# A change to a kernel

A Trainium2 kernel in raw Bass. Each change is traced through the code before it is run; then its result is given, and at the end why.

## The inputs

The reference program's inputs, by name, type and shape:

~~~text
L0_attn_x: float32 [16, 512, 256]
L0_attn_w_qkv: float32 [768, 256]
L0_attn_b_qkv: float32 [768]
L0_attn_w_proj: float32 [256, 256]
L0_attn_b_proj: float32 [256]
L0_attn_pos_independent: float32 [64, 2]
L0_ffn_kernel: bfloat16 [256, 256]
L0_ffn_input_scale: float32 [1]
L0_ffn_kernel_scale: float32 [1]
L0_ffn_bias: bfloat16 [256]
~~~

## The kernel

This version passes the check below. Parts that the changes do not touch are left out, as marked.

~~~python
import itertools
from contextlib import ExitStack
import numpy as np
import concourse.bass as bass
from concourse import mybir
P = 128
B, T, C = 16, 512, 256
H, HD = 16, 16
TT = T // P
CT = C // P
G = 4
HU = H // G
# ... lines 13 to 17 left out
CHUNKS = 12
ROW = G * SLOTS
WJ = [T - P * j for j in range(TT)]
LAST_SLOT = [3, 7, 11]
# ... lines 22 to 50 stand in the diff
    (PV_AT, MT_AT, QK_AT, V_AT, FF_AT, PJ_AT, [T_AT, T_AT])) for i, at in enumerate(ats))]
assert len(ORDER) % 2 == 0
MISC_BANK = {job: n % 2 for n, job in enumerate(ORDER)}
# ... lines 54 to 57 left out
E4_LEAST = 2.0 ** -6
# ... lines 59 to 63 left out
I32 = mybir.dt.int32
# ... lines 65 to 68 left out
def due(jobs, g, k, lag=0):
    return [i for i, (jg, jk) in enumerate(jobs) if SLOTS * jg + jk == SLOTS * g + k - lag]
# ... lines 71 to 78 left out
def build(nc, x, w_qkv, b_qkv, w_proj, b_proj, pos, ffn_w, s_in, s_k, ffn_b, feat_q, feat_k, out):
    with ExitStack() as ctx:
# ... lines 81 to 84 left out
        def sem(name):
            return ctx.enter_context(nc.semaphore(name))
        STK = sb("stacks", [P, PAIRS, 2, T], F32R)
        EXT = sb("low_features", [P, PAIRS // 2, 2, T], F32R)
        PROBS = sb("probs", [P, HU * (T + sum(WJ))], F32)
        X = sb("x_ring", [P, 4, TT, C], F32)
        XN = sb("xn", [P, TT, C], F32)
# ... lines 92 to 97 left out
        AS = sb("attn", [P, 2, CT, T], F32)
# ... lines 99 to 103 left out
        QZ = sb("quant_work", [P, 2, CT, T], F32)
        QT, QM = QZ[:, 0], QZ[:, 1]
        QE = XN[:, :, :].rearrange("p t c -> p (t c)").rearrange("p (a n) -> p a n", n=T)
# ... lines 107 to 113 left out
        RSTD = sb("rstd", [P, TT], F32)
# ... lines 115 to 118 left out
        WL = sb("w_qkvT_lo", [P, CT, 3 * C], F32R)
        PH = sb("w_projT_hi", [P, CT, C], F32R)
        PL = sb("w_projT_lo", [P, CT, C], F32R)
        KQ = sb("ffn_w_q", [P, CT, C], BF16)
        IDF = sb("ident_f32", [P, P], F32)
        NID = sb("neg_ident_f32", [P, P], F32)
        CMQ = sb("causal_mask_q", [P, T], BF16)
        BQ = sb("b_qkv", [P, 6], F32)
        BP = sb("b_proj", [P, C], F32)
# ... lines 128 to 134 left out
        CLO = sb("const_bias_hi", [P, 2], F32R)
        RB = QE
        slabs = PROBS[:, :].rearrange("p (s n) -> p s n", n=T)
# ... lines 138 to 144 stand in the diff
        STB = [ps(f"scoreT_{i}", [P, 512]) for i in "abc"]
        MBS = [ps("misc_a", [P, 512]), ps("misc_b", [P, 512])]
        w_loaded = sem("qk_weights_loaded")
# ... lines 148 to 150 left out
        bp_ready = sem("v_bias_projected")
        bp_made = sem("biases_added")
# ... lines 153 to 160 left out
        consts_made = sem("constants_made")
        ident_steps = sem("identity_steps")
# ... lines 163 to 166 left out
        setup_step = sem("setup_vector_steps")
# ... lines 168 to 171 left out
        kq_made = sem("ffn_weights_quantised")
# ... lines 173 to 179 left out
        xn_ready = sem("xn_ready")
        t_ready = sem("xnT_in_psum")
        xb_ready = sem("xnT_bf16_written")
        xh_ready = sem("xnT_hi_written")
# ... lines 184 to 189 stand in the diff
        s_ready = sem("scores_in_psum")
        max_done = sem("chunk_max_done")
        mh_done = sem("max_hi_written")
        mt_ready = sem("max_T_in_psum")
        mts_ready = sem("max_T_written")
# ... lines 195 to 212 left out
        qz_done = sem("quant_over_done")
        qk_magic = sem("quant_guard_done")
        qe_done = sem("quant_exponent_done")
        qm_done = sem("quant_magic_done")
# ... lines 217 to 240 left out
        def qk_part(m, part):
            at = ((Q_HI, Q_LO), (K_HI, K_LO))[m % 2][part]
            return QKP[:, m // 2, at, m % 2, :]
        def misc_of(kind, i):
            return MBS[MISC_BANK[kind, i]]
        def probs_slot(g, k):
            if k < 8:
                return probs(g, k // 4)[:, k % 4, :]
            o = 2 * HU * T + HU * WJ[1] + (WJ[2] + WJ[3]) * (k % 4)
# ... lines 250 to 252 left out
        def max_rows(g, h):
            o, u = 64 * (h % 2), (HU * g + h) // 2
# ... lines 255 to 262 stand in the diff
            held = [(s, v if isinstance(v, int) else eng.compute_val(v)) for s, v in pairs]
            eng.wait_ge(*always)
            for s, v in held:
                eng.wait_ge(s, v)
        def send_attn(eng, b, g):
            r = 64 * (g % 2)
            eng.dma_start(attn_row(b)[r:r + HU * HD, g // 2, :], OT[0:P:2, :]).then_inc(ot_stored[g % 2], 16)
            eng.dma_start(DEN[32 * g:32 * g + 32, :], OT[1:P:2 * HD, :]).then_inc(den_loaded[g % 2], 16)
        recips = nc.dram_tensor("recips", (H, T), F32, kind="Internal").ap()
        def attn_row(b):
            return AS[:, bass.ds(b % 2, 1), :, :].rearrange("p o a n -> p (o a) n")
# ... lines 274 to 277 left out
        def _(sp):
# ... lines 279 to 281 left out
            def load_stack(b, g):
                for u in (2 * g, 2 * g + 1):
                    sp.dma_start(STK[:, u, :, :].bitcast(F32), QKP[pair_rows(u), u // 4, :, :, :].bitcast(F32)) \
                        .then_inc(stack_loaded[g], 16)
            def load_max(b, g):
                sp.wait_ge(mts_ready, 4 * b + g + 1)
# ... lines 288 to 297 left out
            def spread_recips(b, last):
                if not last:
                    wait_alone(sp, (w_loaded, 16), (rc_stored, 16 * (b + 1)), (t_ready, 2 * (b + 3)))
                else:
                    sp.wait_ge(rc_stored, 16 * (b + 1))
                    sp.wait_ge(qm_done, 2 * B)
# ... lines 304 to 311 left out
            def spread_recips_of(h0, h1, count, n):
                sp.wait_ge(rc_stored, 16 * count)
                sp.wait_ge(div_done, B - 1)
                for lo in range(h0, h1, 8):
                    hi = min(lo + 8, h1)
                    r = HD * (lo % 8)
                    sp.dma_start(RB[r:r + HD * (hi - lo), lo // 8, :],
                                 recips[lo:hi, :].unsqueeze(1).broadcast_to([hi - lo, HD, T])).then_inc(n, 16)
            sp.sem_inc(out_stored, 16)
            sp.sem_inc(rb_loaded, 32)
            sp.sem_inc(stack_loaded[0], 16)
# ... lines 323 to 326 left out
            sp.dma_start(BQ[:, 4:6], b_qkv[2 * C:3 * C].rearrange("(m p) -> p m", p=P),
# ... lines 328 to 330 left out
            sp.dma_start(BP[:, :], b_proj.partition_broadcast(P)).then_inc(small_loaded, 16)
# ... lines 332 to 336 left out
            def load_low_features(g):
                for h in range(HU * g, HU * g + HU):
                    o = 64 * (h % 2)
                    sp.dma_start(EXT[o:o + 32, h // 2, :, :].bitcast(F32),
                                 ext_raw[head_rows(h), :, :, :].bitcast(F32)).then_inc(feat_loaded[g], 16)
            sp.wait_ge(feat_parts, 1)
# ... lines 343 to 352 stand in the diff
            def store_out(b):
                sp.wait_ge(out_ready, 2 * (b + 1))
                sp.dma_start(out[bass.ds(b - 1, 1), :, :].rearrange("o (t p) c -> p (o t) c", p=P),
                             x_slot(b + 3)).then_inc(out_stored, 16)
            def body(b, first, last, load):
# ... lines 358 to 363 stand in the diff
                if load:
                    if not first:
# ... lines 366 to 408 left out
        def _(pe):
            mm = nc.tensor.matmul
# ... lines 411 to 415 left out
            def misc(kind, i, b):
                n = MISC_BANK[kind, i]
                if bank_read[n]:
                    pe.wait_ge(*bank_read[n])
                bank_read[n] = done(kind, i, b)
                return MBS[n]
# ... lines 422 to 427 left out
            def job_T(b, ct):
                if ct == 0:
                    pe.wait_ge(xn_ready, TT * (b + 1))
                bank = misc("T", ct, b - 2)
                for t in range(TT):
                    last = nc.tensor.transpose(bank[:, P * t:P * t + P], XN[:, t, P * ct:P * ct + P], IDF[:, :])
                last.then_inc(t_ready, 1)
            def job_QK(b, m):
                col = P * [0, 2, 1, 3][m]
                if m == 0:
                    pe.wait_ge(xl_ready, 2 * (b + 1))
                bank = misc("QK", m, b - 1)
                split3(bank[:, :], (lambda ct: WH[:, ct, col:col + P], lambda ct: WL[:, ct, col:col + P]),
                       (lambda ct: XH[:, ct, :], lambda ct: XL[:, ct, :]), T).then_inc(qk_ready, 1)
# ... lines 442 to 447 left out
            def job_V(b, i):
                by_tokens(misc("V", i, b - 1), i, XH, XL, lambda ct: WH[:, ct, 2 * C:3 * C], lambda ct: WL[:, ct, 2 * C:3 * C]) \
                    .then_inc(v_ready, 1)
            def job_PJ(b, i):
                if i == 0:
                    pe.wait_ge(al_ready, b + 2)
                by_tokens(misc("PJ", i, b + 1), i, AH, AL, lambda ct: PH[:, ct, :], lambda ct: PL[:, ct, :]).then_inc(pj_ready, 1)
            def job_FF(b, i):
                if i == 0:
                    pe.wait_ge(xq_ready, b + 1)
                    pe.wait_ge(kq_made, 1)
# ... lines 459 to 471 left out
            def scores(b, g, c, n=None):
                early = n is not None
                n = CHUNKS * g + c if n is None else n
                rows, u = rows_of(HU * g + (c % 4 ^ 1))
                if c == 0 and not early:
                    pe.wait_ge(stack_loaded[g], 32 * (b + 1))
                if n >= 3 or not early:
                    pe.wait_ge(max_done, ROW * b + n - 2)
                o = 0
                for qt in QUERY_TILES[c]:
                    w = P * (qt + 1)
                    last = mm(SB_[n % 3][:, o:o + w], STK[rows, u, 0, P * qt:P * qt + P], STK[rows, u, 1, 0:w],
                              start=True, stop=True)
                    o += w
                    if qt == QUERY_TILES[c][-1]:
                        last.then_inc(s_ready, 1)
                    yield
            def scores_T(b, g, k, first):
                n = SLOTS * g + k
                rows, u = rows_of(HU * g + k % 4)
                if k == 0:
                    if isinstance(b, int) and b == 0 and g < 2:
                        pe.wait_ge(feat_loaded[g], 64)
                    pe.wait_ge(max_loaded[g], 64 * (b + 1))
                if n >= 3 or not first:
                    pe.wait_ge(exp_done, ROW * b + n - 2)
                tiles = [k // 4] if k < 8 else [2, 3]
                o = 0
                for j in tiles:
                    bank = STB[n % 3][:, o:o + WJ[j]]
                    o += WJ[j]
                    last = mm(bank, STK[rows, u, 1, P * j:P * j + P], STK[rows, u, 0, P * j:T], start=True, stop=(g >= 2))
                    if g < 2:
                        yield
                        last = mm(bank, EXT[rows, u, 1, P * j:P * j + P], EXT[rows, u, 0, P * j:T],
                                  start=False, stop=True)
                    if j == tiles[-1]:
                        last.then_inc(st_ready, 1)
                    yield
            def in_turn(*streams):
                streams = list(streams)
                while streams:
                    streams = [x for x in streams if next(x, streams) is not streams]
            def pv(b, g, tiles, then):
# ... lines 516 to 522 left out
                for j in tiles:
                    pe.wait_ge(mask_done, 12 * b + 3 * g + min(j, 2) + 1)
                    for i in range(HU):
                        last = mm(bank[32 * i:32 * i + 32, P * j:T],
                                  VA[:, j, HU * g + i, :, :].rearrange("p d a -> p (d a)"),
                                  probs(g, j)[:, i, :], start=(j == 0), stop=(j == TT - 1))
                    if j == 0 and then:
                        job_MT(*then)
                if TT - 1 in tiles:
# ... lines 532 to 535 left out
            def warm(n, bank):
                for _ in range(n):
                    mm(bank[:, :], CMQ[:, 0:P], CMQ[:, :], start=True, stop=True)
            pe.wait_ge(ident_steps, 5)
            warm(8, SB_[0])
            pe.wait_ge(w_loaded, 16)
            for ct in range(CT):
# ... lines 543 to 555 stand in the diff
                job_QK(0, m)
            pe.wait_ge(wv_loaded, 16)
            for ct in range(CT):
                for m in range(2):
                    last = nc.tensor.transpose(SB_[2][:, C * ct + P * m:C * ct + P * m + P],
                                               w_raw[:, 4 + m, P * ct:P * ct + P], IDF[:, :])
# ... lines 562 to 564 left out
            for ct in range(CT):
                for m in range(2):
                    last = nc.tensor.transpose(STB[ct][:, P * m:P * m + P], wp_raw[:, m, P * ct:P * ct + P], IDF[:, :])
                last.then_inc(setup_T, 1)
            for m in (2, 3):
# ... lines 570 to 591 stand in the diff
                if not first and not last:
                    for n in range(2):
                        job = [x for x in ORDER if MISC_BANK[x] == n][-1]
                        bank_read[n] = done(*job, b - 1)
                for g in range(G):
                    nb, ng = (b, g + 2) if g < 2 else (b + 1, g - 2)
# ... lines 598 to 606 stand in the diff
                        if not (first and g == 0):
                            then = None if last and g == 3 else (b, g + 1) if g < 3 else (b + 1, 0)
                            if (g, k) == PV_AT[pg]:
                                pv(pb, pg, range(1) if pg in PV_REST_AT else range(TT), None if pg in PV_REST_AT else then)
                            if pg in PV_REST_AT and (g, k) == PV_REST_AT[pg]:
# ... lines 612 to 620 stand in the diff
                            for i in due(V_AT, g, k):
                                job_V(b + 1, i)
                        for i in due(FF_AT, g, k):
                            job_FF(b, i)
                        if not first:
                            for i in due(PJ_AT, g, k):
                                job_PJ(b - 1, i)
                        if (g, k) == T_AT and more:
                            for i in range(CT):
                                job_T(b + 2, i)
# ... lines 631 to 635 left out
            pv(B - 1, 3, range(TT), None)
            banks = [STB[0], STB[1], SB_[0], SB_[1]]
# ... lines 638 to 650 left out
            for t in range(TT):
                mm(banks[t][:, 0:C], AL[:, 1, P * t:P * t + P], PH[:, 1, :], start=False, stop=True).then_inc(pj_ready, 1)
        @block.scalar
        def _(act):
            A = nc.scalar.activation
# ... lines 656 to 659 left out
            for m in range(4):
                act.dma_start(BQ[:, m:m + 1], b_qkv[P * m:P * m + P].rearrange("(j i) -> i j", j=4),
                              allow_slow_non_contiguous=True).then_inc(bq_loaded, 16)
            def V_evac(b, i):
                act.wait_ge(v_ready, 2 * b + i + 1)
                if i == 0 and not (isinstance(b, int) and b == 0):
                    act.wait_ge(va_ready, b)
                A(VS[:, 2 * i:2 * i + 2, :], misc_of("V", i)[:, :].rearrange("p (t c) -> p t c", c=C), ACT.Copy).then_inc(vs_ready, 1)
            def XH_evac(b, ct):
                act.wait_ge(t_ready, 2 * b + ct + 1)
# ... lines 670 to 680 stand in the diff
                act.wait_ge(max_done, ROW * b + CHUNKS * (g + 1))
                whole = MX[:, g % 2, 0:32].rearrange("p (h i t) -> p h i t", i=2, t=TT)[:, :, 1, :]
                both = MX[:, g % 2, :].rearrange("p (c n) -> p c n", c=2)[:, :, 0:32] \
                    .rearrange("p c (h i t) -> p c h i t", i=2, t=TT)[:, :, :, 0, :]
                A(both.bitcast(F32R), whole.unsqueeze(1).broadcast_to([P, 2, HU, TT]), ACT.Copy).then_inc(mh_done, 1)
            def max_T(b, g):
                act.wait_ge(mt_ready, 4 * b + g + 1)
                A(MTS[:, g % 2, :], misc_of("MT", (g - 1) % G)[0:HU * 2 * TT, 0:P], ACT.Copy, scale=-1.0).then_inc(mts_ready, 1)
# ... lines 689 to 695 stand in the diff
            for ct in range(CT):
                act.wait_ge(setup_T, ct + 1)
                A(WH[:, ct, 0:C], SB_[ct][:, 0:C], ACT.Copy, scale=HD ** -0.5)
                A(WH[:, ct, C:2 * C], SB_[ct][:, C:2 * C], ACT.Copy).then_inc(setup_hi, 1)
            act.wait_ge(bq_loaded, 64)
            A(BQ[:, 0:2], BQ[:, 0:2], ACT.Copy, scale=HD ** -0.5).then_inc(bq_scaled, 1)
            act.wait_ge(nmr_done, 1)
# ... lines 703 to 732 stand in the diff
                    before = (g - 1) % 2, 16 * (2 * b + (g + 1) // 2)
                    act.wait_ge(ot_stored[before[0]], before[1])
                    act.wait_ge(den_loaded[before[0]], before[1])
                A(OT[:, :], misc_of("PV", g)[:, :], ACT.Copy).then_inc(ot_ready, 1)
                if g == 3 and isinstance(b, int) and b == B - 1:
                    act.wait_ge(ot_ready, 4 * B)
                    send_attn(act, b, 3)
            def attn_hi(b, ct):
# ... lines 741 to 743 left out
                A(AH[:, ct, :], attn_row(b)[:, ct, :], ACT.Copy).then_inc(ah_ready, 1)
            def body(b, first, last, more):
                for g in range(G):
                    for k in range(SLOTS):
                        pb, pg = (b, g - 1) if g else (b - 1, 3)
                        if (g, k) == FIRST_MAX_AT if first and g == 0 else k == MAX_AT:
# ... lines 750 to 762 left out
                        w = WJ[k // 4] if k < 8 else WJ[2] + WJ[3]
                        A(probs_slot(g, k), STB[(SLOTS * g + k) % 3][:, 0:w], ACT.Exp).then_inc(exp_done, 1)
# ... lines 765 to 775 stand in the diff
                            for t in due(NORM_AT, g, k):
                                normalise(b + 2, t)
                            for i in due(XH_AT, g, k):
                                XH_evac(b + 2, i)
                                if i == 0:
                                    act.wait_ge(xy_ready, b + 1)
                                XB_evac(b + 2, i)
                        if not first:
                            for ct in due(AH_AT, g, k):
                                attn_hi(b - 1, ct)
                        for i in due(FF_OUT_AT, g, k):
                            act.wait_ge(ff_ready, 2 * b + i + 1)
                            if i == 0 and not last:
                                act.wait_ge(qz_done, b + 2)
                            A(Y1[:, 2 * i:2 * i + 2, :], misc_of("FF", i)[:, :].rearrange("p (t c) -> p t c", c=C),
                              ACT.Identity, scale=SC[:, 3:4]).then_inc(y1_ready, 1)
# ... lines 792 to 797 left out
            for ct in range(CT):
                act.wait_ge(div_done, B + ct)
                act.wait_ge(pj_ready, 2 * B)
                A(AH[:, ct, :], attn_row(B - 1)[:, ct, :], ACT.Copy).then_inc(ah_ready, 1)
        @block.vector
        def _(dve):
            V = nc.vector
            def stats(b, t):
                if t == 0:
                    dve.wait_ge(x_loaded, 16 * (b + 1))
                V.bn_stats(ST6[:, t, :], x_slot(b)[:, t, :]).then_inc(bn_done, 1)
            def aggregate(b):
                if not (isinstance(b, int) and b == 0):
                    dve.wait_ge(ve_done, b)
                    dve.wait_ge(nm_done, b)
                for t in range(TT):
# ... lines 814 to 820 stand in the diff
                bias = [0, 2, 1, 3][m]
                dve.wait_ge(qh_ready, 4 * b + m + 1)
                V.scalar_tensor_tensor(out=qk_part(m, 1), in0=misc_of("QK", m)[:, :], scalar=BQ[:, bias:bias + 1],
                                       in1=qk_part(m, 0)[:, 0, :].bitcast(F32), op0=ALU.add, op1=ALU.subtract) \
                    .then_inc(ql_ready, 1)
            def chunk_max(b, g, c, n=None):
                n, h, o = CHUNKS * g + c if n is None else n, c % 4 ^ 1, 0
                wait_alone(dve, (x_loaded, 16), (s_ready, ROW * b + n + 1))
                for qt in QUERY_TILES[c]:
                    w = P * (qt + 1)
                    bank = SB_[n % 3][:, o:o + w]
                    o += w
                    last = V.tensor_tensor_reduce(bank, bank, CMQ[:, T - w:T], 1.0, LEAST, ALU.add, ALU.max,
                                                  MX[:, g % 2, 8 * h + 4 + qt:8 * h + 5 + qt])
                last.then_inc(max_done, 1)
            def invert(b):
                for i in range(2):
                    dve.wait_ge(den_loaded[i], 32 * (b + 1))
                V.reciprocal(RDEN[:, :], DEN[:, :]).then_inc(rc_ready, 1)
            def result(b, i):
                dve.wait_ge(pj_ready, 2 * b + i + 3)
                dve.wait_ge(xy_ready, b + 1)
                xs = x_slot(b + 4)[:, 2 * i:2 * i + 2, :]
# ... lines 844 to 860 stand in the diff
                step[0] += 1
                ins.then_inc(setup_step, 1)
                dve.wait_ge(setup_step, step[0])
            dve.sem_inc(out_ready, 2)
            dve.wait_ge(ident_steps, 3)
            V.tensor_reduce(ROWC[:, :], IDF[:, :].rearrange("p (a d j) -> p d a j", d=HD, j=4)[:, 0:4, :, :], AX_XY, ALU.add) \
                .then_inc(rows_made, 1)
            for t in range(TT):
                stats(0, t)
            aggregate(0)
            dve.wait_ge(feat_raw, 48)
            q_hi, k_hi = QKP[:, 0, ROWS - 1, 0, :], QKP[:, 0, ROWS - 1, 1, :]
            V.tensor_copy(q_hi, fq_raw)
            V.tensor_copy(k_hi, fk_raw).then_inc(feat_hi, 1)
            dve.wait_ge(feat_hi, 1)
            V.tensor_tensor(ext_raw[:, 1, 0, :], fq_raw, q_hi.bitcast(F32), ALU.subtract)
            V.tensor_tensor(ext_raw[:, 0, 1, :], fk_raw, k_hi.bitcast(F32), ALU.subtract)
            V.tensor_copy(ext_raw[:, 0, 0, :], q_hi.bitcast(F32))
            V.tensor_copy(ext_raw[:, 1, 1, :], k_hi.bitcast(F32)).then_inc(feat_parts, 1)
            for ct in range(CT):
                dve.wait_ge(setup_hi, ct + 1)
                V.scalar_tensor_tensor(out=WL[:, ct, 0:C], in0=SB_[ct][:, 0:C], scalar=HD ** -0.5,
# ... lines 883 to 895 stand in the diff
                            WH[:, :, 2 * C:3 * C].bitcast(F32), ALU.subtract).then_inc(setup_lo, 1)
            for ct in range(CT):
                dve.wait_ge(setup_hi, 4 + ct)
# ... lines 899 to 936 stand in the diff
                        if not first:
                            for i in due(RESULT_AT, g, k):
# ... lines 939 to 941 left out
                        if last and (g, k) == LAST_INVERT_AT:
                            dve.wait_ge(den_loaded[0], 32 * B)
                            dve.wait_ge(den_loaded[1], 32 * B - 16)
                            V.reciprocal(RDEN[0:96, :], DEN[0:96, :]).then_inc(rc_ready, 1)
                        if more:
                            for t in due(STATS_AT, g, k):
                                stats(b + 2, t)
                            if (g, k) == AGGR_AT:
                                aggregate(b + 2)
                        if not last:
                            for part in due(MAGIC_AT, g, k):
                                quant_magic(b + 1, part)
# ... lines 954 to 960 left out
            V.reciprocal(RDEN[96:P, :], DEN[96:P, :]).then_inc(rc_ready, 1)
            for ct in range(CT):
# ... lines 963 to 967 left out
                V.tensor_tensor(at[:, ct, :], at[:, ct, :], RB[:, ct, :], ALU.mult).then_inc(div_done, 1)
                dve.wait_ge(ah_ready, 2 * (B - 1) + ct + 1)
                V.tensor_tensor(AL[:, ct, :], at[:, ct, :], AH[:, ct, :].bitcast(F32), ALU.subtract).then_inc(al_ready, 1)
            dve.wait_ge(xy_ready, B)
            for t in range(TT):
                dve.wait_ge(pj_ready, 2 * B + t + 1)
                xs = x_slot(B - 1)[:, t, :]
                V.tensor_tensor(xs, [STB[0], STB[1], SB_[0], SB_[1]][t][:, 0:C], xs, ALU.add).then_inc(out_ready, 1)
        @block.gpsimd
        def _(pool):
            GP = nc.gpsimd
            def rstd(b):
                if isinstance(b, int) and b == 0:
                    pool.wait_ge(mv_done, 4)
                else:
                    wait_alone(pool, (ident_steps, 3), (mv_done, 4 * b + 4), (nmr_done, b))
                GP.tensor_scalar(VE[:, :], MV[:, :, 1], 1.0, EPS, ALU.mult, ALU.add).then_inc(ve_done, 1)
                pool.wait_ge(ve_done, b + 1)
                GP.tensor_tensor(RSTD[:, :], VE[:, :], NH[:, :], ALU.pow).then_inc(rstd_done, 1)
                GP.tensor_scalar(NM[:, :], MV[:, :, 0], -1.0, 0.0, ALU.mult, ALU.add).then_inc(nm_done, 1)
                pool.wait_ge(nm_done, b + 1)
                pool.wait_ge(rstd_done, b + 1)
                GP.tensor_tensor(NMR[:, :], NM[:, :], RSTD[:, :], ALU.mult).then_inc(nmr_done, 1)
            def quant_scale(b):
                if isinstance(b, int) and b == 0:
                    pool.wait_ge(xb_ready, 2)
                else:
                    wait_alone(pool, (ident_steps, 3), (xb_ready, 2 * (b + 1)), (xq_ready, b))
                GP.tensor_scalar(QT, XB[:, :, :], SC[:, 2:3], 1.0, ALU.mult, ALU.mult).then_inc(qt_done, 1)
                GP.tensor_scalar(QM, XB[:, :, :], SC[:, 2:3], E4_OVER, ALU.mult, ALU.mult).then_inc(qz_done, 1)
                wait_alone(pool, (ident_steps, 3), (qz_done, b + 1))
                GP.tensor_scalar(QM, QM, 0.0, E4_MAGIC, ALU.mult, ALU.add).then_inc(qk_magic, 1)
            def quant_round(b):
                pool.wait_ge(qm_done, 2 * (b + 1))
                GP.tensor_tensor(QT, QT, QM, ALU.add).then_inc(qr_done, 1)
            def quant_write(b):
                pool.wait_ge(qr_done, b + 1)
                pool.wait_ge(ff_ready, 2 * b)
                GP.tensor_tensor(XQ[:, :, :], QT, QM, ALU.subtract).then_inc(xq_ready, 1)
            def mask(b, g, i):
                wait_alone(pool, (ident_steps, 3), (exp_done, ROW * b + SLOTS * g + LAST_SLOT[i] + 1))
# ... lines 1009 to 1013 left out
            def ffn_bias(b):
                pool.wait_ge(y1_ready, 2 * (b + 1))
                GP.tensor_tensor(Y1[:, :, :], Y1[:, :, :], BF[:, :].unsqueeze(1).broadcast_to([P, TT, C]),
                                 ALU.add).then_inc(y2_ready, 1)
            def add_ffn(b):
# ... lines 1019 to 1021 left out
                GP.tensor_tensor(xs, xs, Y1[:, :, :], ALU.add).then_inc(xy_ready, 1)
            def add_bias(b):
                pool.wait_ge(xn_ready, TT * (b + 1))
                pool.wait_ge(bp_made, 1)
# ... lines 1026 to 1028 left out
            def v_beside_ones(b, first):
                if first:
                    pool.wait_ge(vs_ready, 2)
                else:
                    wait_alone(pool, (ident_steps, 3), (vs_ready, 2 * (b + 1)), (pv_done, 4 * b))
                GP.tensor_scalar(VA[:, :, :, :, 0].rearrange("p t h d -> p (t h d)"), VS[:, :, :].rearrange("p t c -> p (t c)"),
                                 1.0, 0.0, ALU.mult, ALU.add).then_inc(va_ready, 1)
            def divide(b):
                at = attn_row(b)
                wait_alone(pool, (ident_steps, 3), (rb_loaded, 32 * (b + 2)), (ot_stored[0], 32 * (b + 1)),
                           (ot_stored[1], 32 * (b + 1)))
                GP.tensor_tensor(at, at, RB, ALU.mult).then_inc(div_done, 1)
            def attn_parts(b):
                at = attn_row(b)
                wait_alone(pool, (ident_steps, 3), (ah_ready, 2 * (b + 1)))
                GP.tensor_tensor(AL[:, :, :], at, AH[:, :, :].bitcast(F32), ALU.subtract) \
                    .then_inc(al_ready, 1)
            def const_rows():
# ... lines 1047 to 1050 left out
                GP.tensor_tensor(q, row(0, T), row(1, T), ALU.add).then_inc(const_made, 1)
                GP.tensor_tensor(CPART[:, 0, :], row(2, 2), row(3, 2), ALU.add).then_inc(cpart_step, 1)
# ... lines 1053 to 1058 left out
                GP.tensor_tensor(CPART[:, 4, :], CPART[:, 1, :], CPART[:, 0, :], ALU.add).then_inc(cpart_step, 1)
# ... lines 1060 to 1063 left out
            GP.memset(IDF[:, :], 0.0).then_inc(ident_steps, 1)
            pool.wait_ge(ident_steps, 1)
            GP.affine_select(out=IDF[:, :], in_=IDF[:, :], compare_op=ALU.not_equal, fill=1.0, base=0,
                             pattern=[[-1, P]], channel_multiplier=1).then_inc(ident_steps, 2)
            GP.memset(CMQ[:, :], 0.0).then_inc(ident_steps, 1)
            pool.wait_ge(ident_steps, 4)
            GP.affine_select(out=CMQ[:, T - P:T], in_=CMQ[:, T - P:T], compare_op=ALU.is_ge, fill=MASKED, base=0,
                             pattern=[[-1, P]], channel_multiplier=1).then_inc(ident_steps, 1)
            GP.memset(NH[:, :], -0.5).then_inc(ident_steps, 1)
            pool.wait_ge(ident_steps, 6)
            GP.memset(MX[:, :, :], 0.0).then_inc(consts_made, 1)
            GP.memset(NID[:, :], 0.0).then_inc(ident_steps, 1)
            pool.wait_ge(ident_steps, 7)
            GP.affine_select(out=NID[:, :], in_=NID[:, :], compare_op=ALU.not_equal, fill=-1.0, base=0,
                             pattern=[[-1, P]], channel_multiplier=1).then_inc(ident_steps, 1)
            GP.memset(EXT[:, :, 0, :].bitcast(F32), 0.0).then_inc(consts_made, 1)
            GP.memset(EXT[:, :, 1, :].bitcast(F32), 1.0).then_inc(consts_made, 1)
            GP.memset(HEAD[:, :], 1.0).then_inc(head_made, 1)
            rstd(0)
            for step, (sign, base) in enumerate(((1, 0), (-1, HD - 1))):
                pool.wait_ge(head_made, step + 1)
                GP.affine_select(out=HEAD[:, :], in_=HEAD[:, :], compare_op=ALU.is_ge, fill=0.0, base=base,
                                 pattern=[[-sign * HD, 2], [0, HD], [-sign * 2 * HD, 4]], channel_multiplier=sign).then_inc(head_made, 1)
# ... lines 1087 to 1092 stand in the diff
            pool.wait_ge(kq_step, 2)
            GP.tensor_scalar(km, km, 0.0, E4_MAGIC, ALU.mult, ALU.add).then_inc(kq_step, 1)
            pool.wait_ge(kq_step, 5)
            GP.tensor_tensor(kt, kt, km, ALU.add).then_inc(kq_step, 1)
# ... lines 1097 to 1104 stand in the diff
                        quant_round(b)
                    if g == 1 and not last:
                        quant_scale(b + 1)
                    if g == 2 and more:
                        rstd(b + 2)
# ... lines 1110 to 1151 left out
~~~

## The check

Each version is built for the chip and then run in the instruction-level simulator with its race detector on. The run must end, and the outputs must be finite and agree with the reference within bounds. A version can fail by a data race, a semaphore race, a deadlock, NaN or inf, wrong values, a read of memory that it has not written, or a refusal by the build. The simulator fills memory that was never written with NaN and refuses most reads of bytes that still belong to an earlier tile.

## Change 1, to the kernel above

~~~diff
--- before.py
+++ after.py
@@ -22,29 +22,26 @@
 QUERY_TILES = [(3,)] * 4 + [(2,)] * 4 + [(1, 0)] * 4
 PV_AT = [(1, 0), (2, 3), (3, 3), (0, 0)]
 PV_REST_AT = {0: (1, 3), 3: (0, 3)}
-MT_AT, FIRST_MT_AT = [(0, 3), (1, 3), (2, 3), (3, 3)], (0, 5)
+MT_AT, FIRST_MT_AT = [(0, 3), (1, 3), (2, 3), (3, 3)], (0, 2)
 QK_AT = [(0, 6), (0, 9), (1, 6), (1, 9)]
 V_AT = [(2, 6), (2, 9)]
 FF_AT = [(2, 0), (2, 0)]
 PJ_AT = [(3, 0), (3, 6)]
-T_AT, FIRST_T_AT = (3, 9), (0, 1)
+T_AT = (3, 9)
 OUT_AT = 4
-FIRST_MT_OUT_AT = (0, 6)
-MAX_AT, FIRST_MAX_AT = 2, (0, 4)
+FIRST_MT_OUT_AT = (0, 3)
+MAX_AT, FIRST_MAX_AT = 2, (0, 1)
 QK_HI_AT, QK_LO_AT = [(0, 6), (0, 9), (1, 6), (1, 9)], [(0, 7), (0, 10), (1, 7), (1, 10)]
 V_OUT_AT = [(2, 6), (2, 9)]
 AH_AT = [(2, 2), (2, 3)]
 FF_OUT_AT = [(2, 0), (2, 1)]
 RESULT_AT = [(3, 1), (3, 6)]
 NORM_AT = [(3, 1), (3, 3), (3, 4), (3, 6)]
-XH_AT, FIRST_XH_AT = [(3, 9), (3, 10)], [(0, 2), (0, 2)]
-XL_AT, FIRST_XL_AT = [(3, 9), (0, 2)], [(0, 3), (0, 3)]
+XH_AT = [(3, 9), (3, 10)]
+XL_AT = [(3, 9), (0, 2)]
 INVERT_AT, LAST_INVERT_AT = (0, 8), (3, 8)
 STATS_AT, AGGR_AT = [(1, 3), (1, 3), (1, 6), (1, 6)], (1, 7)
 MAGIC_AT = [(2, 1), (2, 2), (2, 3)]
-EARLY = 4
-FIRST_UNIT = [[(1 + n // CHUNKS, n % CHUNKS) for n in range(EARLY + a, EARLY + e)]
-              for a, e in [(2 * k, 2 * k + 2) for k in range(8)] + [(16 + k, 17 + k) for k in range(4)]]
 FIRST_CHUNKS = [0, 1, 4, 5, 8, 9, 2, 3, 6, 7, 10, 11]
 KINDS = ("PV", "MT", "QK", "V", "FF", "PJ", "T")
 ORDER = [(KINDS[kind], i) for _, kind, i in sorted((at, kind, i) for kind, ats in enumerate(
@@ -138,7 +135,8 @@
         w_raw = slabs[:, 0:3, :].rearrange("p s n -> p (s n)").rearrange("p (m c) -> p m c", c=C)
         wp_raw = AS[:, 0, 0, :].rearrange("p (b c) -> p b c", c=C)
         fq_raw, fk_raw = AS[:, 1, 0, :], AS[:, 1, 1, :]
-        kt, ke, km = QZ[:, 0, 0, :], QZ[:, 0, 1, :], QZ[:, 1, 0, :]
+        kt, ke, km = slabs[:, 4, :], slabs[:, 5, :], slabs[:, 6, :]
+        QE0 = AS[:, 1, :, :]
         kern_raw = XQ[:, 0, :].rearrange("p (a c) -> p a c", c=C)
         ext_raw = slabs[:, 8:12, :].rearrange("p (i a) n -> p i a n", a=2).bitcast(F32R)
         SB_ = [ps(f"score_{i}", [P, 512]) for i in "abc"]
@@ -184,6 +182,7 @@
         xl_ready = sem("xnT_lo_written")
         qk_ready = sem("qk_in_psum")
         qh_ready = sem("qk_hi_written")
+        qc_ready = sem("first_qk_hi_copied")
         ql_ready = sem("qk_lo_written")
         stack_loaded = [sem(f"stack{g}_loaded") for g in range(G)]
         max_loaded = [sem(f"max{g}_in_stack") for g in range(G)]
@@ -255,8 +254,8 @@
             if g < 2:
                 return EXT[o + 32:o + 34, u, 0, :].bitcast(F32)
             return STK[o + 11:o + 16:4, u, 0, :].bitcast(F32)
-        def send_max(eng, g):
-            for h in range(HU):
+        def send_max(eng, g, heads=range(HU)):
+            for h in heads:
                 eng.dma_start(max_rows(g, h), MTS[2 * TT * h:2 * TT * h + 2 * TT, g % 2, :].bitcast(F32)) \
                     .then_inc(max_loaded[g], 16)
         def wait_alone(eng, always, *pairs):
@@ -343,10 +342,12 @@
             sp.wait_ge(consts_made, 3)
             load_low_features(0)
             sp.wait_ge(ql_ready, 2)
+            sp.wait_ge(qc_ready, 2)
             for u, loaded in enumerate((first_pair, stack_loaded[0])):
                 sp.dma_start(STK[:, u, :, :].bitcast(F32), QKP[pair_rows(u), 0, :, :, :].bitcast(F32)).then_inc(loaded, 16)
             load_stack(0, 1)
             sp.wait_ge(ql_ready, 4)
+            sp.wait_ge(qc_ready, 4)
             sp.wait_ge(const_made, 2)
             load_stack(0, 2)
             load_low_features(1)
@@ -358,6 +359,9 @@
                 if not first:
                     sp.wait_ge(st_ready, ROW * b)
                 load_stack(b, 3)
+                if first:
+                    sp.wait_ge(mts_ready, 1)
+                    send_max(sp, 0, (0, 1))
                 if not first:
                     regroup(b - 1, 3, False)
                 load_max(b, 1)
@@ -543,13 +547,18 @@
                 for m in range(4):
                     last = nc.tensor.transpose(by_pairs(SB_[ct][:, P * m:P * m + P]), w_raw[:, m, P * ct:P * ct + P], IDF[:, :])
                 last.then_inc(setup_T, 1)
+            warm(7, STB[2])
+            banks = [misc("T", ct, -2) for ct in range(CT)]
+            for t in range(TT):
+                pe.wait_ge(xn_ready, t + 1)
+                for ct in range(CT):
+                    last = nc.tensor.transpose(banks[ct][:, P * t:P * t + P], XN[:, t, P * ct:P * ct + P], IDF[:, :])
+                    if t == TT - 1:
+                        last.then_inc(t_ready, 1)
             pe.wait_ge(head_made, 3)
             pe.wait_ge(feat_raw, 48)
             mm(STB[1][:, 0:2], HEAD[:, :], POS[:, 0:1].broadcast_to([P, 2]), start=True, stop=True).then_inc(csum_ready, 1)
             warm(4, STB[2])
-            for ct in range(CT):
-                job_T(0, ct)
-            warm(3, STB[2])
             pe.wait_ge(setup_lo, 2)
             for m in range(2):
                 pe.wait_ge(xb_ready, m + 1)
@@ -570,22 +579,31 @@
                 job_QK(0, m)
             pe.wait_ge(setup_lo, 5)
             pe.wait_ge(bq_scaled, 1)
-            for ct in range(CT):
-                for i, w in enumerate((PH, PL)):
-                    last = mm(STB[0][:, 0:C], BQ[:, 4 + ct:5 + ct].broadcast_to([P, P]), w[:, ct, :].bitcast(F32),
-                              start=(ct == 0 and i == 0), stop=(ct == CT - 1 and i == 1))
-            last.then_inc(bp_ready, 1)
-            for i in range(2):
-                job_V(0, i)
+            def project_bias():
+                for ct in range(CT):
+                    for i, w in enumerate((PH, PL)):
+                        last = mm(STB[0][:, 0:C], BQ[:, 4 + ct:5 + ct].broadcast_to([P, P]), w[:, ct, :].bitcast(F32),
+                                  start=(ct == 0 and i == 0), stop=(ct == CT - 1 and i == 1))
+                last.then_inc(bp_ready, 1)
             pe.wait_ge(first_pair, 16)
             for n, c in enumerate(FIRST_CHUNKS):
                 if n == CHUNKS // 2:
                     pe.wait_ge(stack_loaded[0], 32)
                 in_turn(scores(0, 0, c, n))
+                if n in (2, 4):
+                    job_V(0, n // 2 - 1)
+                elif n == 7:
+                    project_bias()
+                elif n == 9:
+                    for ct in range(CT):
+                        job_T(1, ct)
+                else:
+                    warm(1, STB[2])
             pe.wait_ge(ident_steps, 8)
             job_MT(0, 0)
-            for c in range(EARLY):
+            for c in range(CHUNKS):
                 in_turn(scores(0, 1, c))
+                warm(1, STB[2])
             pe.wait_ge(consts_made, 4)
             pe.wait_ge(bp_made, 1)
             def body(b, first, last, more):
@@ -598,9 +616,7 @@
                     ahead = not (last and g >= 2)
                     for k in range(SLOTS):
                         pb, pg = (b, g - 1) if g else (b - 1, 3)
-                        if first and g == 0:
-                            in_turn(scores_T(b, g, k, first), itertools.chain(*(scores(b, i, c) for i, c in FIRST_UNIT[k])))
-                        elif ahead:
+                        if ahead:
                             in_turn(scores_T(b, g, k, first), scores(nb, ng, k))
                         else:
                             in_turn(scores_T(b, g, k, first))
@@ -612,9 +628,6 @@
                                 pv(pb, pg, range(1, TT), then)
                         if first and (g, k) == FIRST_MT_AT:
                             job_MT(b, 1)
-                        if (g, k) == FIRST_T_AT and first:
-                            for i in range(CT):
-                                job_T(1, i)
                         if not last:
                             for i in due(QK_AT, g, k):
                                 job_QK(b + 1, i)
@@ -670,11 +683,10 @@
                 A(XH[:, ct, :], misc_of("T", ct)[:, :], ACT.Copy).then_inc(xh_ready, 1)
             def XB_evac(b, ct):
                 A(XB[:, ct, :], misc_of("T", ct)[:, :], ACT.Copy).then_inc(xb_ready, 1)
-            def QK_evac(b, m, first):
+            def QK_evac(b, m):
                 act.wait_ge(qk_ready, 4 * b + m + 1)
-                if not first:
-                    for g in ((0, 1) if m < 2 else (2, 3)):
-                        act.wait_ge(stack_loaded[g], 32 * b)
+                for g in ((0, 1) if m < 2 else (2, 3)):
+                    act.wait_ge(stack_loaded[g], 32 * b)
                 bias = [0, 2, 1, 3][m]
                 A(qk_part(m, 0), misc_of("QK", m)[:, :].unsqueeze(1).broadcast_to([P, 2, T]), ACT.Identity, bias=BQ[:, bias:bias + 1]).then_inc(qh_ready, 1)
             def max_hi(b, g):
@@ -689,7 +701,8 @@
             def normalise(b, t):
                 if t == 0:
                     act.wait_ge(t_ready, 2 * b)
-                    act.wait_ge(qm_done, 2 * b)
+                    if not (isinstance(b, int) and b == 1):
+                        act.wait_ge(qm_done, 2 * b)
                 wait_alone(act, (w_loaded, 16), (nmr_done, b + 1))
                 A(XN[:, t, :], x_slot(b)[:, t, :], ACT.Identity, scale=RSTD[:, t:t + 1], bias=NMR[:, t:t + 1]) \
                     .then_inc(xn_ready, 1)
@@ -703,30 +716,41 @@
             for t in range(TT):
                 A(XN[:, t, :], x_slot(0)[:, t, :], ACT.Identity, scale=RSTD[:, t:t + 1], bias=NMR[:, t:t + 1]) \
                     .then_inc(xn_ready, 1)
+            for ct in range(CT):
+                XH_evac(0, ct)
             act.wait_ge(csum_ready, 1)
             A(CSUM[:, :], STB[1][:, 0:2], ACT.Copy).then_inc(csum_copied, 1)
             for ct in range(CT):
-                XH_evac(0, ct)
+                act.wait_ge(xl_ready, ct + 1)
                 XB_evac(0, ct)
             act.wait_ge(bq_scaled, 1)
+            def first_QK_evac(m):
+                act.wait_ge(qk_ready, m + 1)
+                bias = [0, 2, 1, 3][m]
+                for i, ready in enumerate((qh_ready, qc_ready)):
+                    A(qk_part(m, 0)[:, i, :], misc_of("QK", m)[:, :], ACT.Identity, bias=BQ[:, bias:bias + 1]).then_inc(ready, 1)
             for m in (0, 1):
-                QK_evac(0, m, True)
+                first_QK_evac(m)
             act.wait_ge(setup_T, 3)
             A(WH[:, :, 2 * C:3 * C], SB_[2][:, :].rearrange("p (a c) -> p a c", c=C), ACT.Copy).then_inc(setup_hi, 1)
             for ct in range(CT):
                 act.wait_ge(setup_T, 4 + ct)
                 A(PH[:, ct, :], STB[ct][:, 0:C], ACT.Copy).then_inc(setup_hi, 1)
             for m in (2, 3):
-                QK_evac(0, m, True)
+                first_QK_evac(m)
+            for t in range(TT):
+                normalise(1, t)
             for i in range(2):
                 V_evac(0, i)
             max_hi(0, 0)
             max_T(0, 0)
             act.wait_ge(mts_ready, 1)
-            send_max(act, 0)
-            act.wait_ge(setup_step, 3)
-            for t in range(TT):
-                normalise(1, t)
+            send_max(act, 0, (2, 3))
+            act.wait_ge(qz_done, 1)
+            for ct in range(CT):
+                XH_evac(1, ct)
+                XB_evac(1, ct)
+            act.wait_ge(kq_made, 1)
             def out_T(b, g, skip_wait):
                 act.wait_ge(pv_done, 4 * b + g + 1)
                 if not skip_wait:
@@ -765,11 +789,8 @@
                         if first and (g, k) == FIRST_MT_OUT_AT:
                             max_T(b, 1)
                         if not last:
-                            for i in due(FIRST_XH_AT if first else [], g, k):
-                                XH_evac(1, i)
-                                XB_evac(1, i)
                             for i in due(QK_HI_AT, g, k):
-                                QK_evac(b + 1, i, False)
+                                QK_evac(b + 1, i)
                             for i in due(V_OUT_AT, g, k):
                                 V_evac(b + 1, i)
                         if more:
@@ -814,7 +835,10 @@
                     wait_alone(dve, (x_loaded, 16), (bn_done, 4 * b + t + 1))
                     V.bn_aggr(MV[:, t, :], ST6[:, t, :]).then_inc(mv_done, 1)
             def T_lo(b, ct):
-                dve.wait_ge(xb_ready, 2 * b + ct + 1)
+                if isinstance(b, int) and b == 0:
+                    dve.wait_ge(xh_ready, ct + 1)
+                else:
+                    dve.wait_ge(xb_ready, 2 * b + ct + 1)
                 V.tensor_tensor(XL[:, ct, :], misc_of("T", ct)[:, :], XH[:, ct, :].bitcast(F32), ALU.subtract) \
                     .then_inc(xl_ready, 1)
             def QK_lo(b, m):
@@ -844,17 +868,18 @@
                 V.tensor_tensor(xs, misc_of("PJ", i)[:, :].rearrange("p (t c) -> p t c", c=C), xs, ALU.add) \
                     .then_inc(out_ready, 1)
             def quant_magic(b, part):
+                exponents = QE0 if isinstance(b, int) and b == 0 else QE
                 if part == 0:
                     if isinstance(b, int) and b < 2:
                         dve.wait_ge(qk_magic, b + 1)
                     else:
                         wait_alone(dve, (x_loaded, 16), (qk_magic, b + 1), (div_done, b - 1))
-                    V.tensor_scalar(QE.bitcast(I32), QT.bitcast(I32), 0x7F800000, None, ALU.bitwise_and) \
+                    V.tensor_scalar(exponents.bitcast(I32), QT.bitcast(I32), 0x7F800000, None, ALU.bitwise_and) \
                         .then_inc(qe_done, 1)
                 else:
                     dve.wait_ge(qe_done, b + 1)
                     ct = part - 1
-                    V.scalar_tensor_tensor(out=QM[:, ct], in0=QE[:, ct], scalar=E4_LEAST, in1=QM[:, ct],
+                    V.scalar_tensor_tensor(out=QM[:, ct], in0=exponents[:, ct], scalar=E4_LEAST, in1=QM[:, ct],
                                            op0=ALU.max, op1=ALU.mult).then_inc(qm_done, 1)
             step = [0]
             def then(ins):
@@ -883,13 +908,16 @@
                                        in1=WH[:, ct, 0:C].bitcast(F32), op0=ALU.mult, op1=ALU.subtract)
                 V.tensor_tensor(WL[:, ct, C:2 * C], SB_[ct][:, C:2 * C], WH[:, ct, C:2 * C].bitcast(F32),
                                 ALU.subtract).then_inc(setup_lo, 1)
-            for ct in range(CT):
-                T_lo(0, ct)
-            QK_lo(0, 0)
             dve.wait_ge(small_loaded, 16 * 7)
             then(V.reciprocal(SC[:, 4:5], SC[:, 1:2]))
             then(V.reciprocal(SC[:, 2:3], SC[:, 0:1]))
             then(V.tensor_tensor(SC[:, 3:4], SC[:, 0:1], SC[:, 1:2], ALU.mult))
+            for ct in range(CT):
+                T_lo(0, ct)
+            for t in range(TT):
+                stats(1, t)
+            aggregate(1)
+            QK_lo(0, 0)
             QK_lo(0, 1)
             dve.wait_ge(setup_hi, 3)
             V.tensor_tensor(WL[:, :, 2 * C:3 * C], SB_[2][:, :].rearrange("p (a c) -> p a c", c=C),
@@ -899,38 +927,35 @@
                 V.tensor_tensor(PL[:, ct, :], STB[ct][:, 0:C], PH[:, ct, :].bitcast(F32), ALU.subtract) \
                     .then_inc(setup_lo, 1)
             QK_lo(0, 2)
+            quant_magic(0, 0)
+            quant_magic(0, 1)
+            QK_lo(0, 3)
+            quant_magic(0, 2)
+            dve.wait_ge(ident_steps, 5)
+            dve.wait_ge(consts_made, 1)
+            for n, c in enumerate(FIRST_CHUNKS):
+                chunk_max(0, 0, c, n)
+            dve.wait_ge(bp_ready, 1)
+            V.tensor_tensor(BP[:, :], STB[0][:, 0:C], BP[:, :], ALU.add).then_inc(bp_made, 1)
             dve.wait_ge(kq_step, 3)
             V.tensor_scalar(ke.bitcast(I32), kt.bitcast(I32), 0x7F800000, None, ALU.bitwise_and).then_inc(kq_step, 1)
             dve.wait_ge(kq_step, 4)
             V.scalar_tensor_tensor(out=km, in0=ke, scalar=E4_LEAST, in1=km, op0=ALU.max, op1=ALU.mult) \
                 .then_inc(kq_step, 1)
-            QK_lo(0, 3)
-            dve.wait_ge(ident_steps, 5)
-            dve.wait_ge(bp_ready, 1)
-            V.tensor_tensor(BP[:, :], STB[0][:, 0:C], BP[:, :], ALU.add).then_inc(bp_made, 1)
-            dve.wait_ge(consts_made, 1)
-            for n, c in enumerate(FIRST_CHUNKS):
-                chunk_max(0, 0, c, n)
-            for t in range(TT):
-                stats(1, t)
-            aggregate(1)
-            for c in range(EARLY):
+            for c in range(CHUNKS):
                 chunk_max(0, 1, c)
-            for part in range(3):
-                quant_magic(0, part)
+                if c in (6, 8):
+                    T_lo(1, c // 2 - 3)
             def body(b, first, last, more):
                 for g in range(G):
                     nb, ng = (b, g + 2) if g < 2 else (b + 1, g - 2)
                     ahead = not (last and g >= 2)
                     for k in range(SLOTS):
-                        if first and g == 0:
-                            for i, c in FIRST_UNIT[k]:
-                                chunk_max(b, i, c)
-                        elif ahead:
+                        if ahead:
                             chunk_max(nb, ng, k)
                         if not last:
-                            for i in due(FIRST_XL_AT if first and g == 0 else XL_AT, g, k):
-                                if g < 3 or more:
+                            for i in due(XL_AT, g, k):
+                                if not (first and g == 0) and (g < 3 or more):
                                     T_lo(b + 1 if g < 3 else b + 2, i)
                             for i in due(QK_LO_AT, g, k):
                                 QK_lo(b + 1, i)
@@ -1087,6 +1112,9 @@
             GP.memset(VA[:, :, :, :, 1].rearrange("p t h d -> p (t h d)"), 1.0).then_inc(consts_made, 1)
             const_rows()
             pool.wait_ge(setup_step, 3)
+            quant_scale(0)
+            pool.wait_ge(xn_ready, TT)
+            rstd(1)
             kr = XQ[:, 0, :]
             GP.tensor_scalar(kt, kr, SC[:, 4:5], 1.0, ALU.mult, ALU.mult).then_inc(kq_step, 1)
             GP.tensor_scalar(km, kr, SC[:, 4:5], E4_OVER, ALU.mult, ALU.mult).then_inc(kq_step, 1)
@@ -1097,8 +1125,6 @@
             pool.wait_ge(kq_step, 6)
             GP.tensor_tensor(KQ[:, :, :].rearrange("p a c -> p (a c)"), kt, km, ALU.subtract).then_inc(kq_made, 1)
             pool.wait_ge(kq_made, 1)
-            quant_scale(0)
-            rstd(1)
             def body(b, first, last, more):
                 for g in range(G):
                     if g == 0:
~~~

### Trace

1. The hunks in order.
- Constants: `FIRST_MT_AT` becomes (0, 2), `FIRST_MT_OUT_AT` (0, 3), `FIRST_MAX_AT` (0, 1); `FIRST_T_AT`, `FIRST_XH_AT`, `FIRST_XL_AT`, `EARLY` and `FIRST_UNIT` go.
- `kt, ke, km` move to slabs 4, 5, 6 of `PROBS`; `QE0 = AS[:, 1]` is new.
- `qc_ready` is new; `send_max` takes heads; SP waits on `qc_ready` and sends heads 0 and 1.
- PE setup: T(0) runs token by token; V(0), the bias projection and T(1) move into the first-chunk loop, before `job_MT(0, 0)`; all 12 chunks of unit 1 follow it.
- PE body: the special first unit and its T(1) go.
- ACT: `first_QK_evac` makes two copies; `normalise(1)` comes early; `XH_evac(1)`/`XB_evac(1)` follow `max_T(0, 0)` and `send_max`.
- DVE: `T_lo(0)` waits on `xh_ready`; stats(1) and quant_magic(0) come early; `T_lo(1)` sits inside the unit-1 chunk loop.
- Pool: `quant_scale(0)` and `rstd(1)` move before the weight quantisation.

2. Do the new homes of `kt, ke, km` meet live data? `w_raw` covers slabs 0 to 2 and `ext_raw` slabs 8 to 11, so 4 to 6 are free of both. The exps write PROBS later, and ACT first passes `act.wait_ge(kq_made, 1)`. The last reader is the Pool subtraction that increments `kq_made`. Closed.

3. Is `QE0` safe over `fq_raw`/`fk_raw`? Both are read in printed DVE code before quant_magic(0, 0). Its write waits for `qk_magic` 1, which Pool gives after `const_rows()`, whose body is partly left out. Reads happen there, if at all, before that increment. Skipping `qm_done` in `normalise(1)` fits, because quantisation 0 no longer uses XN.

4. T(0): ACT reads bank ct for XH, DVE waits `xh_ready, ct + 1`, ACT then waits `xl_ready, ct + 1` for XB, and PE waits `xb_ready, m + 1`. The three readers of one bank are serial. `quant_scale(0)` waits `xb_ready` 2, after all of this. Nothing wrong there.

5. The two-copy QK evacuation. ACT copy i=0 increments `qh_ready`; copy i=1 reads the same bank again and increments `qc_ready`. DVE's `QK_lo(0, m)` waits only `qh_ready`, so ACT and DVE may read one bank together. The Trainium skill's PSUM page says any two of the three engines on one bank and quadrant at once collide, reads included. SP's STK loads are covered by `sp.wait_ge(qc_ready, 2)` and 4. For PE's reuse of bank 0 by QK(0, 2), the only printed wait that could help is the one from `done("QK", 0, -1)`. That body is left out, but it is unchanged and cannot name the new `qc_ready`. If it names `ql_ready`, copy i=1 of m=0 is not ordered before that write. In time, the ACT copy starts with the DVE op and probably ends about when it does. This is an open hazard, possible on the PE side.

6. Misc banks. Sorting the jobs by time, then kind, gives: PV3 0, MT0 1, QK0 0, QK1 1, PV0 0, MT1 1, QK2 0, QK3 1, FF0 0, FF1 1, PV1 0, MT2 1, V0 0, V1 1, PJ0 0, PV2 1, MT3 0, PJ1 1, T0 0, T1 1. Twenty jobs, even, so the assert holds. `max_T(0, 0)` reads `misc_of("MT", (g - 1) % G)`, which is MT3, bank 0.

7. PE setup by hand. In the first-chunk loop n=2 writes V0 to bank 0 and n=4 writes V1 to bank 1. n=7 projects the bias. n=9 runs `job_T(1, 0)` to bank 0 and `job_T(1, 1)` to bank 1. These need `xn_ready` 8, which `normalise(1)` gives early on ACT, after `nmr_done` 2 from Pool's `rstd(1)` and DVE's aggregate(1). They also need the V banks read; V_evac(0) comes on ACT before `max_hi`. No cycle to this point.

8. Next on PE is `job_MT(0, 0)`, into bank 0, which holds T(1, 0). When is T(1, 0) read? On ACT the order is
`max_hi(0, 0)`, `max_T(0, 0)`, `act.wait_ge(mts_ready, 1)`, `send_max(act, 0, (2, 3))`, `act.wait_ge(qz_done, 1)`, then `XH_evac(1, ct)`. And `max_T` begins with `act.wait_ge(mt_ready, 4 * b + g + 1)`, that is `mt_ready` 1, the product of `job_MT(0, 0)`. So every reader of T(1, 0) stands behind the job that would overwrite it.

9. Does `job_MT` wait for that bank? `misc` does `if bank_read[n]: pe.wait_ge(*bank_read[n])`, and job_T(1, 0) left `bank_read[0] = done("T", 0, -1)`. The body of `done` is left out. In steady code the last reader of a T bank is `T_lo`, which waits `xb_ready` before reading, so the release that protects the bank is `xl_ready`, value 3 for T(1, 0). `xb_ready` 3 would hang in the same manner, since XB_evac(1, 0) also lies behind `max_T`.

10. Follow the cycle: PE at `job_MT(0, 0)` waits for `xl_ready` 3. DVE gives it in `T_lo(1, 0)`, which waits `xb_ready` 3. ACT gives that only after `max_T(0, 0)`, stuck on `mt_ready` 1, which only PE gives. A second cycle exists on DVE: `if c in (6, 8): T_lo(1, c // 2 - 3)` puts `T_lo(1, 0)` after chunk_max(0, 1, 6), which needs `s_ready` 19, while PE issues `scores(0, 1, c)` only after `job_MT(0, 0)`. Before the change T(1) came in the body at (0, 1), after MT(0, 0), with its ACT evacuation at (0, 2) and `T_lo` at (0, 3), so no such loop stood there.

11. Could another bank free it? There are two misc banks and T(1) fills both, so no parity removes the conflict. All queues keep their program order here, so no schedule escapes.

12. Remaining places. `send_max`: SP sends heads 0 and 1, ACT heads 2 and 3, 64 in all for `max_loaded[0]`. SP stands behind `mts_ready` 1 and merely joins the stall. The bias projection into STB[0] follows `setup_lo` 5, so the weight transposes are already read, and DVE adds it after `bp_ready` 1; PE's later `warm` calls use STB[2]. These add no fault.

13. Weighing. The unordered second QK copy (step 5) comes earlier and could be reported as a bank conflict or race, but it depends on timing or on how strictly the detector treats reads. The circular wait of steps 8 to 10 holds on every schedule. The forecast is that PE, ACT and DVE stop around `job_MT(0, 0)` and the run deadlocks, with a race report as the main alternative.

Verdict before the run: it deadlocks (chance of passing: 3 in 100).

### Result

The version failed with a data race.

~~~text
PsumBankConflict: PSUM bank conflict (core 0): DVE READ(misc_a) and the earlier Activation READ(misc_a) both use PSUM bank 6, partitions 0-31, and nothing orders them: the earlier instruction is Activation instruction #23 and engine DVE is only synchronized with Activation instructions through #22.
Prior Instruction I-2664 : ACT Activation out=[dt.float32r@qk_parts_set+1024:[[8192, 128], [1, 512]]] in=[dt.float32@misc_a_set:[[512, 128], [1, 512]], dt.float32@b_qkv_set:[[6, 128], [1, 1]], 1, 0] func=ActivationFunctionType.Identity  update:S[first_qk_hi_copied]++1
Current Instruction I-3643 : DVE TensorScalarPtr wait:S[qk_hi_written]>=1 out=[dt.float32r@qk_parts_set+2048:[[8192, 128], [1, 512]]] in=[dt.float32@misc_a_set:[[512, 128], [1, 512]], dt.float32@b_qkv_set:[[6, 128], [1, 1]], dt.float32@qk_parts_set:[[8192, 128], [1, 512]]] op0=AluOpType.add reverse0=False op1=AluOpType.subtract reverse1=False apply_transpose=False is_tensor_scalar_addr=False is_scalar_tensor_tensor=True is_tensor_tensor_scan=False negate_second_output=False  update:S[qk_lo_written]++1
~~~

## Trying a fix

Step 5: I-2664 increments `first_qk_hi_copied` after reading `misc_a`, bank 6; I-3643 waits only for `qk_hi_written` 1, hence #22, not #23. `QK_lo` must also await `qc_ready`, which also covers a bank release by `ql_ready`. Steps 8 to 10 require `job_T(1, ct)` after `job_MT(0, 0)`.

~~~diff
--- before.py
+++ after.py
@@ -595,7 +595,4 @@
                 elif n == 7:
                     project_bias()
-                elif n == 9:
-                    for ct in range(CT):
-                        job_T(1, ct)
                 else:
                     warm(1, STB[2])
@@ -604,5 +601,9 @@
             for c in range(CHUNKS):
                 in_turn(scores(0, 1, c))
-                warm(1, STB[2])
+                if c == 2:
+                    for ct in range(CT):
+                        job_T(1, ct)
+                else:
+                    warm(1, STB[2])
             pe.wait_ge(consts_made, 4)
             pe.wait_ge(bp_made, 1)
@@ -845,4 +846,6 @@
                 bias = [0, 2, 1, 3][m]
                 dve.wait_ge(qh_ready, 4 * b + m + 1)
+                if isinstance(b, int) and b == 0:
+                    dve.wait_ge(qc_ready, m + 1)
                 V.scalar_tensor_tensor(out=qk_part(m, 1), in0=misc_of("QK", m)[:, :], scalar=BQ[:, bias:bias + 1],
                                        in1=qk_part(m, 0)[:, 0, :].bitcast(F32), op0=ALU.add, op1=ALU.subtract) \
~~~

All four first `QK_lo` reads now follow both ACT copies. T(1) at unit-1 chunk 2 waits likely for `mts_ready` 1 and `vs_ready` 2, both reachable; it still precedes DVE's first `T_lo(1, 0)` after chunk 6, and V(0) has finished with XH and XL. The semaphore counts stay. The main risk is in left-out lines: `done`, `const_rows`, and any other use of slabs 4 to 6 or `AS[:, 1]`. Chance of passing: 77 in 100.

The patched version passed the check.

The run confirms that the bank conflict is gone and that nothing else fails; the patched version was not run on a chip. The wait on `qc_ready` cures the fault and gives up the overlap of the first `QK_lo` calls with ACT's second copy. The wait on `qc_ready` was not tested without moving T(1), so the deadlock remains unproven. The release of a bank by `ql_ready` is a guess at the left-out `done`.

## Why change 1 failed

The deciding rule comes from the message and the PSUM page of the Trainium skill: two engines in one bank and quadrant at the same time collide, reads included, so each pair of such accesses needs an order.

Before the change one activation wrote both halves through `unsqueeze(1).broadcast_to([P, 2, T])`, so its single increment followed ACT's only read of the bank.

A chip could be harmed too, where the two reads overlap in time: the page measured ScalarE and VectorE reads colliding and returning mostly wrong data.

The trace in hindsight. Step 5 found the pair, but ended with "possible on the PE side". Step 13 then ranked it low because "it depends on timing or on how strictly the detector treats reads". The printed waits settle this without timing: the failing `QK_lo` has no wait on `qc_ready`, so the order is missing on every schedule. The page cited in step 5 already counts two reads as a collision.

Program order settles the rank as well. ACT runs `first_QK_evac(0)` long before `max_T(0, 0)`, and the stall at `job_MT(0, 0)` cannot hold it back, so the conflict is met first. The forecast of a deadlock in step 13 and in the verdict was therefore wrong for this run.

The circular wait of steps 8 to 10 is likely real but was never reached in a run, and it rests on the left-out bodies of `done` and `job_MT`. Its numbers recount correctly: `xl_ready` 3, `s_ready` 19, and bank 0 for the output of `job_MT(0, 0)`, which is the job MT3 in step 6's list. The patched version does not have it, since `job_T(1, ct)` now follows `job_MT(0, 0)`, at `c == 2`.

To carry over. When one PSUM evacuation is split into two instructions with separate semaphores, check that every access of another engine to the same bank and quadrant is ordered against each of the two reads, before it or after it. Step 4 shows a lawful order with the DVE read between two ACT reads. Rank an unordered pair by where it stands in the program, not by whether the timings look likely to overlap.
